# A change to a kernel

A Trainium2 kernel in Tile. Each change is traced through the code before it is run; then its result is given, and at the end why.

## The inputs

From the reference program:

~~~python
kernel_name = 'mk_hybrid_d2_jaxref_r8_71ad12'
~~~

The reference program's inputs, by name, type and shape:

~~~text
L0_attn_a_hidden_states: float32 [1, 2048, 128]
L0_attn_a_Wq: float32 [128, 128]
L0_attn_a_bq: float32 [128]
L0_attn_a_Wk: float32 [128, 128]
L0_attn_a_bk: float32 [128]
L0_attn_a_Wv: float32 [128, 128]
L0_attn_a_bv: float32 [128]
L0_attn_a_Wo: float32 [128, 128]
L0_attn_a_bo: float32 [128]
L0_attn_b_Wi: float32 [128, 128]
L0_attn_b_Wp: float32 [128, 128]
L0_attn_b_palette: float32 [128, 16, 16]
L0_attn_b_W1: float32 [17, 64]
L0_attn_b_b1: float32 [64]
L0_attn_b_W2: float32 [64, 64]
L0_attn_b_b2: float32 [64]
L0_attn_b_Wc: float32 [64, 2]
L0_attn_b_bc: float32 [2]
L0_attn_b_Wm: float32 [64, 1]
L0_attn_b_bm: float32 [1]
L0_attn_b_Wo: float32 [1, 128, 128]
L0_ffn_w_shared_in: float32 [128, 256]
L0_ffn_w_shared_out: float32 [128, 128]
L0_ffn_w1_shared: float32 [128, 256]
L0_ffn_w2: float32 [8, 128, 128]
L0_ffn_w_gate: float32 [128, 8]
L0_ffn_gate_bias: float32 [8]
L1_attn_a_wq: float32 [128, 128]
L1_attn_a_wk: float32 [128, 128]
L1_attn_a_wv: float32 [128, 128]
L1_attn_a_wo: float32 [128, 128]
L1_attn_b_q_w: float32 [128, 128]
L1_attn_b_k_w: float32 [128, 128]
L1_attn_b_v_w: float32 [128, 128]
L1_attn_b_o_w: float32 [128, 128]
L1_attn_b_cs_w1: float32 [32, 128]
L1_attn_b_cs_b1: float32 [32]
L1_attn_b_cs_w2: float32 [16, 32]
L1_attn_b_cs_b2: float32 [16]
L1_attn_b_decay_params: float32 [16, 8]
L1_ffn_gate_w: float32 [8, 128]
L1_ffn_expert_bias: float32 [8]
L1_ffn_w_up: float32 [8, 176, 128]
L1_ffn_w_down: float32 [8, 128, 176]
L1_ffn_shared_w_up: float32 [176, 128]
L1_ffn_shared_w_down: float32 [128, 176]
~~~

## The kernel

This version passes the check below. Parts that the changes do not touch are left out, as marked.

~~~python
import math
from contextlib import ExitStack
import concourse.bass as bass
import concourse.tile as tile
from concourse import mybir
from concourse._compat import with_exitstack
F32 = mybir.dt.float32
BF16 = mybir.dt.bfloat16
U32 = mybir.dt.uint32
I32 = mybir.dt.int32
AF = mybir.ActivationFunctionType
ALU = mybir.AluOpType
AX = mybir.AxisListType
PSUM = bass.MemoryType.PSUM
DRAM = bass.MemoryType.DRAM
P = 128
T = 2048
NT = T // P
TILES = [1, 2, 2, 2, 2, 2, 2, 2, 1]
NG = len(TILES)
FIRST = [sum(TILES[:g]) for g in range(NG)]
W = max(TILES) * P
BANK = 512
HEADS, HD = 16, 8
E = 8
TOPK = 15
HID1 = 176
HC = HID1 // 2
PAL = 16
MASKED = -1.0e30
LOWEST = -3.0e38
class Recorder:
    ENGINES = {"vector": "DVE", "scalar": "ACT", "tensor": "PE", "gpsimd": "POOL", "sync": "SP"}
    HOP = 0.12
    AHEAD = 5000
    TABLES = {"Exp": 1, "Gelu": 2, "Silu": 3, "Sigmoid": 4, "Sqrt": 5, "Tanh": (1, 2, 4)}
    class Proxy:
        def __init__(self, rec, name):
            self.rec, self.name = rec, name
        def __getattr__(self, method):
            return lambda *a, **k: self.rec.add(self.name, method, a, k)
    def __init__(self, nc):
        self.nc, self.ops, self.urgent = nc, [], False
        self.kinds, self.masks = {}, {}
        for name in self.ENGINES:
            setattr(self, name, self.Proxy(self, name))
    class View:
        def __init__(self, ap, buf):
            self.ap, self.buf = ap, buf
            self.shape, self.dtype = ap.shape, ap.dtype
        def __getitem__(self, key):
            return Recorder.View(self.ap[key], self.buf)
        def __getattr__(self, name):
            return lambda *a, **k: Recorder.View(getattr(self.ap, name)(*a, **k), self.buf)
        def placed(self):
            tile = self.buf["kind"]["tiles"][self.buf["slot"]]
            if self.buf["slot"] == 0:
                return self.ap
            if tile.dtype != self.ap.dtype:
                tile = tile.bitcast(self.ap.dtype)
            return bass.AP(tile.tensor, self.ap.offset, [list(d) for d in self.ap.ap])
    def buffer(self, tag, shape, dt, bufs, pool, strict=False):
        if tag not in self.kinds:
            tiles = [pool.tile(shape, dt, tag=f"{tag}{i}", name=f"{tag}{i}") for i in range(bufs)]
            self.kinds[tag] = dict(tag=tag, tiles=tiles, strict=strict)
        kind = self.kinds[tag]
        tile = kind["tiles"][0]
        whole = tile[tuple(slice(None) for _ in tile.shape)]
        return self.View(whole, dict(kind=kind, slot=None))
    def add(self, engine, method, args, kw):
        self.ops.append(
            dict(
                engine=self.ENGINES[engine], proxy=engine, method=method, args=list(args), kw=kw,
                index=len(self.ops), urgent=self.urgent, deps=set(),
            )
        )
    def views(self, op):
        for n, a in [(f"arg{i}", a) for i, a in enumerate(op["args"])] + list(op["kw"].items()):
            if n == "in_offset":
                a = a[0]
            if isinstance(a, (self.View, bass.AP)):
                yield n in ("out", "arg0", "accum_out"), a
    def lifetimes(self):
        for op in self.ops:
            op["views"] = list(self.views(op))
            op["bufs"] = []
            for _, a in op["views"]:
                if isinstance(a, self.View) and not any(a.buf is b for b in op["bufs"]):
                    op["bufs"].append(a.buf)
        for kind in self.kinds.values():
            kind.update(turn=[], next=0, early=0, slots=[dict(buf=None, free=0.0) for _ in kind["tiles"]])
        for op in self.ops:
            for b in op["bufs"]:
                if b.get("slot") is None and "first" not in b:
                    b.update(first=op["index"], left=0, early=False, end=0.0)
                    b["kind"]["turn"].append(b)
                if "first" in b:
                    b["last"] = op["index"]
                    b["left"] += 1
        for kind in self.kinds.values():
            marks = sorted([(b["first"], 1) for b in kind["turn"]] + [(b["last"] + 0.5, -1) for b in kind["turn"]])
            live = kind["most"] = 0
            for _, step in marks:
                live += step
                kind["most"] = max(kind["most"], live)
            if kind["most"] > len(kind["tiles"]):
                raise ValueError(f"too few buffers of {kind['tag']}: {kind['most']}")
    def room(self, op):
        at, taken = 0.0, []
        for b in op["bufs"]:
            if b["slot"] is not None:
                at = max(at, b.get("from", 0.0))
                continue
            kind = b["kind"]
            if kind["turn"][kind["next"]] is not b:
                if kind["early"] >= len(kind["tiles"]) - kind["most"]:
                    return None
                if op["index"] > self.oldest + self.AHEAD:
                    return None
                if kind["strict"]:
                    if not b["wants"] <= self.gone:
                        return None
                    for c in b["with"]:
                        k = c["kind"]
                        if c["slot"] is None and k is not kind and k["turn"][k["next"]] is not c:
                            if k["early"] >= len(k["tiles"]) - k["most"] or all(s["buf"] for s in k["slots"]):
                                return None
            free = [s for s in kind["slots"] if s["buf"] is None and not any(s is t for t in taken)]
            if not free:
                return None
            s = min(free, key=lambda s: s["free"])
            taken.append(s)
            at = max(at, s["free"])
        return at
    def take(self, op, end):
        for b in op["bufs"]:
            kind = b["kind"]
            if b["slot"] is None:
                free = [i for i, s in enumerate(kind["slots"]) if s["buf"] is None]
                b["slot"] = min(free, key=lambda i: kind["slots"][i]["free"])
                slot = kind["slots"][b["slot"]]
                slot["buf"], b["from"] = b, slot["free"]
                if kind["turn"][kind["next"]] is not b:
                    b["early"] = True
                    kind["early"] += 1
                while kind["next"] < len(kind["turn"]) and kind["turn"][kind["next"]]["slot"] is not None:
                    passed = kind["turn"][kind["next"]]
                    if passed["early"]:
                        passed["early"] = False
                        kind["early"] -= 1
                    kind["next"] += 1
            if "first" not in b:
                continue
            b["left"] -= 1
            b["end"] = max(b["end"], end)
            if not b["left"]:
                slot = kind["slots"][b["slot"]]
                slot["buf"], slot["free"] = None, b["end"] + self.HOP
                if b["early"]:
                    b["early"] = False
                    kind["early"] -= 1
    def region(self, a):
        ap, of = (a.ap, id(a.buf)) if isinstance(a, self.View) else (a, a.tensor.name)
        t = ap.tensor
        size = mybir.dt.size(ap.dtype)
        dims = [list(d) for d in ap.ap]
        key = (of, ap.offset, size, tuple(map(tuple, dims)))
        if key not in self.masks:
            space = str(t._space) if hasattr(t, "_space") else bass.MemoryType.DRAM
            if bass.MemoryType.PSUM in space:
                bits = 1
            elif "SB" in space:
                row = dims[0][0]
                offs = {ap.offset % row * size}
                for stride, n in dims[1:]:
                    if stride:
                        offs = {o + i * stride * size for o in offs for i in range(n)}
                bits = 0
                for o in offs:
                    bits |= 1 << (o // 4)
            else:
                lo = ap.offset
                hi = lo + sum(s * (n - 1) for s, n in dims)
                lo, hi = lo // 64, hi // 64
                bits = ((1 << (hi - lo + 1)) - 1) << lo
            self.masks[key] = (of, bits)
        return self.masks[key]
    def depend(self):
        seen = {}
        for op in self.ops:
            writes = [a for out, a in op["views"] if out]
            reads = [a for out, a in op["views"] if not out]
            op["busy"], op["done"] = self.cost(op, writes, reads)
            if op["method"] == "matmul" and not op["kw"].get("start"):
                reads.append(writes[0])
            for ap in reads:
                name, bits = self.region(ap)
                wr, rd = seen.setdefault(name, ([], []))
                op["deps"].update(w[0] for w in wr if w[1] & bits)
                rd.append([op["index"], bits])
            for ap in writes:
                name, bits = self.region(ap)
                for entries in seen.setdefault(name, ([], [])):
                    for e in entries:
                        if e[1] & bits:
                            op["deps"].add(e[0])
                            e[1] &= ~bits
                    entries[:] = [e for e in entries if e[1]]
                seen[name][0].append([op["index"], bits])
            op["deps"].discard(op["index"])
    def cost(self, op, writes, reads):
        def count(a):
            n = 1
            for d in list(a.ap.ap if isinstance(a, self.View) else a.ap)[1:]:
                n *= d[1]
            return n
        e, m, kw = op["engine"], op["method"], op["kw"]
        n = max(count(a) for a in writes + reads) if m == "tensor_reduce" else max(map(count, writes))
        if "dma" in m:
            busy = {"POOL": 0.6, "SP": 0.1, "ACT": 0.1}[e]
            if m == "indirect_dma_start":
                return 1.0, 3.0
            size = 4.0 * n * 128
            return busy, 2.4 + size / 150e3
        if e == "PE":
            if m == "transpose":
                return (0.40, 0.55) if mybir.dt.size(reads[0].dtype) == 4 else (0.3, 0.45)
            if mybir.dt.size(reads[0].dtype) == 4:
                busy = 0.3 + n * 2.2e-3
            else:
                busy = 0.15 + n * 0.75e-3
            return busy, busy + 0.15
        if e == "ACT":
            busy = 0.14 + n * 0.9e-3
            return busy, busy + 0.1
        if e == "POOL":
            busy = 0.1 + n * 2.4e-3
            if op["args"][-1:] == (ALU.pow,):
                busy = 1.0 + n * 0.01
            return busy, busy + 0.1
        if m == "tensor_tensor_scan":
            busy = 0.06 + n * 2.1e-3
        elif m == "reciprocal":
            busy = 0.06 + n * 6.4e-3
        elif m in ("max", "max_index", "match_replace"):
            busy = 0.08 + max(map(count, reads + writes)) * 1.05e-3
        elif m == "bn_stats":
            busy = 0.06 + count(reads[0]) * 1.1e-3
        else:
            busy = 0.06 + n * 1.1e-3
        return busy, busy + 0.13
    def table(self, op):
        if op["method"] != "activation":
            return None
        for a in list(op["args"]) + list(op["kw"].values()):
            name = getattr(a, "name", None)
            if name in self.TABLES:
                return self.TABLES[name]
        return None
    def schedule(self):
        self.lifetimes()
        self.depend()
        ops = self.ops
        after = [[] for _ in ops]
        left = [len(o["deps"]) for o in ops]
        for o in ops:
            for d in o["deps"]:
                after[d].append(o["index"])
        own = {}
        for o in ops:
            for b in o["bufs"]:
                own.setdefault(id(b), set()).add(o["index"])
        for o in ops:
            for b in o["bufs"]:
                if not b["kind"]["strict"]:
                    continue
                mine, start = own[id(b)], b["first"]
                stack, wants = list(o["deps"]), b.setdefault("wants", set())
                while stack:
                    d = stack.pop()
                    if d < start:
                        wants.add(d)
                    elif d not in mine:
                        stack.extend(ops[d]["deps"])
                b.setdefault("with", []).extend(c for c in o["bufs"] if c is not b and c["slot"] is None)
        self.gone, self.oldest = set(), 0
        start_at = [0.0] * len(ops)
        ready = {e: [] for e in self.ENGINES.values()}
        free = dict.fromkeys(ready, 0.0)
        for o in ops:
            if not left[o["index"]]:
                ready[o["engine"]].append(o["index"])
        order, current = [], None
        while any(ready.values()):
            best = None
            begins = {}
            for engine, r in ready.items():
                for i in r:
                    t = self.room(ops[i])
                    if t is None:
                        continue
                    t = begins[i] = max(t, start_at[i], free[engine])
                    if best is None or t < best[0]:
                        best = (t, engine)
            at, engine = best
            can = [i for i in ready[engine] if begins.get(i, 1e18) <= at + 1e-9]
            def rank(i):
                o = ops[i]
                key = i - (10**7 if o["urgent"] else 0)
                if engine == "ACT":
                    t = self.table(o)
                    if t is not None and current is not None:
                        fits = current in t if isinstance(t, tuple) else t == current
                        if not fits and at - start_at[i] < 12.0:
                            key += 10**6
                return key
            i = min(can, key=rank)
            o = ops[i]
            ready[engine].remove(i)
            self.gone.add(i)
            while self.oldest in self.gone:
                self.oldest += 1
            begin = at
            if engine == "ACT":
                t = self.table(o)
                if t is not None and not (current in t if isinstance(t, tuple) else t == current):
                    current = t[0] if isinstance(t, tuple) else t
                    begin += 1.3
            free[engine] = begin + o["busy"]
            self.take(o, begin + o["done"])
            order.append((begin, len(order), i))
            for j in after[i]:
                q = ops[j]
                t = begin + o["done"] + (self.HOP if q["engine"] != engine else 0.0)
                start_at[j] = max(start_at[j], t)
                left[j] -= 1
                if not left[j]:
                    ready[q["engine"]].append(j)
        if len(order) < len(ops):
            raise ValueError("the schedule stands still")
        self.span = max(t + ops[i]["done"] for t, _, i in order)
        return [ops[i] for _, _, i in sorted(order)]
    def issue(self):
        order = self.schedule()
        self.ops = []
        real = lambda a: a.placed() if isinstance(a, self.View) else a
        for o in order:
            args = [real(a) for a in o["args"]]
            kw = {
                k: bass.IndirectOffsetOnAxis(ap=real(a[0]), axis=a[1]) if k == "in_offset" and a else real(a)
                for k, a in o["kw"].items()
            }
            getattr(getattr(self.nc, o["proxy"]), o["method"])(*args, **kw)
@with_exitstack
def hybrid_kernel(ctx: ExitStack, tc: tile.TileContext, ins: dict, out: bass.AP):
    nc = Recorder(tc.nc)
    hold = ctx.enter_context(tc.tile_pool(name="hold", bufs=1))
    psum = ctx.enter_context(tc.tile_pool(name="psum", bufs=1, space=PSUM))
    dram = ctx.enter_context(tc.tile_pool(name="dram", bufs=1, space=DRAM))
    def turn(tag, shape, dt, bufs, pool):
        return nc.buffer(tag, shape, dt, bufs, pool)
    def bank(name):
        return nc.buffer("bank", [P, BANK], F32, 4, psum, strict=True)
    def tw(name, width=W):
        return turn("tw", [P, W], F32, 18, hold)[:, :width]
    def t2k(name):
        return turn("t2k", [P, 512], F32, 6, hold)
    def t4k(name):
        return turn("t4k", [P, 1024], F32, 5, hold)
    def t8k(name):
        return turn("t8k", [P, T], F32, 4, hold)
    def small(shape, name, dt=F32, bufs=3):
        return turn(name, shape, dt, bufs, hold)
    def keep(shape, name, dt=F32):
        b = turn(name, shape, dt, 1, hold)
        b.buf["slot"] = 0
        return b
    xs = keep([P, NT, P], "x")
    x = []
    for g in range(NG):
        xg = xs[:, FIRST[g] : FIRST[g] + TILES[g], :]
        nc.sync.dma_start(
            out=xg, in_=ins["x"][FIRST[g] * P : (FIRST[g] + TILES[g]) * P, :].rearrange("(j p) c -> p j c", p=P)
        )
        x.append(xg)
    loaded = {}
    CAST = ("m_up", "m_down")
    def w(name):
        if name not in loaded:
            src = ins[name]
            t = keep(list(src.shape), name, BF16 if name in CAST else F32)
            queue = nc.gpsimd if name in CAST else nc.sync
            queue.dma_start(out=t, in_=src)
            loaded[name] = t
        return loaded[name]
    names = """ident i8 bounds
        a_wq a_wk a_wv a_bq a_bk a_bv ones_blk col a_wo a_bo
        f_in f_gate f_gbias f_w2 f_out
        b_wi b_wp b_pal b_wo b_w1 b_w1d b_b1 b_w2 b_b2 b_wcm b_bcm gmask keep kneg tpos i16
        l_wq l_wk l_wv l_wo
        m_gate m_bias m_up m_down m_sup m_sdown
        d_wq d_wk d_wv d_w1 d_b1 d_w2 d_b2 d_decay d_wo"""
    for name in names.split():
        w(name)
    ident, i8 = w("ident"), w("i8")
    identb = keep([P, P], "identb", BF16)
    nc.vector.tensor_copy(identb, ident)
    mhalf = keep([P, W // P], "mhalf", F32)
    nc.gpsimd.memset(mhalf, -0.5)
    ones = keep([P, W], "ones", F32)
    nc.gpsimd.memset(ones, 1.0)
    def add_to_x(g, pt):
        nc.vector.tensor_tensor(
            x[g], x[g], pt[:, : TILES[g] * P].rearrange("p (j c) -> p j c", c=P), ALU.add
        )
    def normed_T(g):
        n = TILES[g]
        st = small([P, W // P, 6], "ln_st")[:, :n]
        mv = small([P, W // P, 2], "ln_mv")[:, :n]
        rstd = small([P, W // P], "ln_rstd")[:, :n]
        xn = tw("ln_xn", n * P).rearrange("p (j c) -> p j c", c=P)
        for j in range(n):
            nc.vector.bn_stats(out=st[:, j, :], in_=x[g][:, j, :])
# ... lines 424 to 432 left out
    def transposed(src, name, dst=None):
        n = src.shape[1]
        pt = bank(f"{name}_ps")
        for j in range(n):
            nc.tensor.transpose(pt[:, j * P : (j + 1) * P], src[:, j, :], ident)
        dst = tw(name, n * P) if dst is None else dst
        nc.scalar.copy(dst, pt[:, : n * P])
        return dst
    def project(name, xnT, lhsT):
        pt = bank(f"{name}_ps")[:, : xnT.shape[1]]
        nc.tensor.matmul(pt, lhsT=lhsT, rhs=xnT, start=True, stop=True)
        return pt
    def out_product(g, name, src, weight):
        py = bank(f"{name}_ps")
        for j in range(TILES[g]):
            c = slice(j * P, (j + 1) * P)
            nc.tensor.matmul(py[:, c], lhsT=src[:, c], rhs=weight, start=True, stop=True)
        add_to_x(g, py)
    def router_logits(name, xnT, weight):
        n = xnT.shape[1] // P
        pl = bank(f"{name}_ps")
        for j in range(n):
            nc.tensor.matmul(
                pl[:, j * E : (j + 1) * E], lhsT=xnT[:, j * P : (j + 1) * P], rhs=weight, start=True, stop=True
            )
        return pl[:, : n * E].rearrange("p (j e) -> p j e", e=E)
    def top2(vals):
# ... lines 460 to 466 left out
            nc.vector.max(out=mx[:, j, :], in_=vals[:, j, :])
            nc.vector.max_index(out=ix[:, j, :], in_max=mx[:, j, :], in_values=vals[:, j, :])
        nc.vector.tensor_copy(ixf, ix[:, :, 0:2])
        for s in range(2):
            nc.vector.tensor_tensor(
                oh[:, s],
                i8.unsqueeze(1).to_broadcast([P, n, E]),
                ixf[:, :, s : s + 1].to_broadcast([P, n, E]),
                ALU.is_equal,
            )
        nc.vector.tensor_tensor(hot, oh[:, 0], oh[:, 1], ALU.add)
        return hot
    NQ, TB = 4, 8
    BR, ROW = 19, 34
    RP = 32
    RING = RP // NQ * (NQ * ROW + TB)
    DS = 18
    BW = 36
    BIG, TINY = 3.0e38, 1.0e-18
    NBLK = T // TB
    CAP = 10.0 / 0.9
    rows = keep([P, RING], "da_rows")
    outs = keep([P, 2 * RP * DS], "da_outs")
    peak = keep([P, 1], "da_peak")
    carry = keep([P, HD], "da_carry")
    bounds = turn("da_bounds", [P, 2 * NQ * BW], F32, 1, psum)
    state_ps = turn("da_state", [P, BANK], F32, 1, psum)
    ktok_dram = dram.tile([T, P], F32, tag="da_ktok", name="da_ktok")
    nc.gpsimd.memset(rows, 0.0)
    nc.gpsimd.memset(outs, 0.0)
    nc.vector.memset(peak, 0.0)
    nc.vector.memset(carry, 0.0)
    nc.vector.tensor_copy(bounds, w("bounds"))
    def start_of(pair):
        return (pair % RP) * ROW + TB * ((pair % RP) // NQ)
    def strided(t, base, *dims):
        ap = t.ap[:, base : base + 1]
        ap = bass.AP(ap.tensor, ap.offset, [list(ap.ap[0])] + [list(d) for d in dims])
        return nc.View(ap, t.buf)
    nc.gpsimd.memset(strided(rows, 0, (NQ * ROW + TB, RP // NQ), (ROW, NQ)), -BIG)
    delta = {}
    def delta_qkv(g):
        _, xnT = normed_T(g)
        res = {}
        for nm in ("q", "k", "v"):
            pt = project(f"da_{nm}", xnT, w(f"a_w{nm}"))
            t = tw(f"da_{nm}", TILES[g] * P)
            nc.scalar.activation(t, pt, AF.Identity, bias=w(f"a_b{nm}"), scale=1.0)
            res[nm] = t
        for nm in ("k", "q"):
            t = res[nm]
            sq = tw("da_sq", TILES[g] * P)
            nc.gpsimd.tensor_tensor(sq, t, t, ALU.mult)
            pt = project("da_ss", sq, w("ones_blk"))
            n = tw("da_n", TILES[g] * P)
            nc.vector.tensor_scalar(n, pt, 1e-24, None, ALU.max)
            nc.scalar.activation(n, n, AF.Sqrt)
            nc.vector.reciprocal(n, n)
            nc.gpsimd.tensor_tensor(t, t, n, ALU.mult)
        return res
    def delta_prepare(g):
        d = delta_qkv(g)
        k, v = d["k"], d["v"]
        ev = lambda t: t.rearrange("p (n i) -> p n i", i=2)[:, :, 0]
        od = lambda t: t.rearrange("p (n i) -> p n i", i=2)[:, :, 1]
        n = TILES[g] * P
        NP = n // 2
        pr = tw("da_pp", NP)
        nc.gpsimd.tensor_tensor(pr, ev(k), od(k), ALU.mult)
        pa = bank("da_aps")[:, :NP]
        nc.tensor.matmul(pa, lhsT=w("ones_blk"), rhs=pr, start=True, stop=True)
        a, lo = tw("da_a", NP), tw("da_lo", NP)
        nc.scalar.activation(lo, pa, AF.Abs, scale=0.9)
# ... lines 540 to 542 left out
        nc.vector.reciprocal(ia, a)
        bound = small([P, W // 2], "da_bound", bufs=3)[:, :NP]
        nc.scalar.activation(bound, ia, AF.Abs)
        ke, kl, ks, vl = (small([P, W], f"da_{nm}", bufs=3)[:, :n] for nm in ("ke", "kl", "ks", "vl"))
        nc.scalar.copy(ev(ke), ev(k))
        nc.scalar.activation(ev(kl), ev(k), AF.Copy, scale=0.9)
# ... lines 549 to 555 left out
        kd = tw("da_kd", n).rearrange("p (j c) -> p j c", c=P)
        pt = bank("da_ktps")[:, :n]
        for j in range(TILES[g]):
            nc.tensor.transpose(pt[:, j * P : (j + 1) * P], ks[:, j * P : (j + 1) * P], ident)
        nc.scalar.copy(kd, pt.rearrange("p (j c) -> p j c", c=P))
        nc.sync.dma_start(
            out=ktok_dram[FIRST[g] * P : FIRST[g] * P + n, :].rearrange("(j p) c -> p j c", p=P), in_=kd
        )
        q = small([P, W], "da_q", bufs=3)[:, :n]
        nc.gpsimd.tensor_copy(q, d["q"])
        d.update(q=q, ke=ke, kl=kl, ks=ks, vl=vl, bound=bound, dc=small([P, W], "da_dc", bufs=2)[:, :n])
        delta[g] = d
    def of(name, b, n=1):
        parts, at = [], 0
        while n > 0 and b < NBLK:
            g = group_of[b // 16]
            i = b - FIRST[g] * 16
            m = min(n, TILES[g] * 16 - i)
            parts.append((delta[g][name][:, i * TB : (i + m) * TB], at * TB))
            at, b, n = at + m, b + m, n - m
        return parts
    coefs = {}
    group_of = [g for g in range(NG) for _ in range(TILES[g])]
    kbs = [keep([P, 16, P], f"da_kb{i}") for i in range(2)]
    for kb in kbs:
        nc.gpsimd.memset(kb, 0.0)
    def delta_tokens(r):
        kb = kbs[r % 2]
        for q in range(4):
            for i in range(4):
                nc.sync.dma_start(
                    out=kb[32 * q + TB * i : 32 * q + TB * (i + 1)].rearrange("p (n i) c -> p n i c", i=4)[
                        :, :, i, 32 * q : 32 * (q + 1)
                    ],
                    in_=ktok_dram[r * P : (r + 1) * P, 32 * q : 32 * (q + 1)].rearrange(
                        "(n i t) c -> t n i c", n=4, i=4
                    )[:, :, i, :],
                )
# ... lines 594 to 639 left out
    def delta_r(b, pr):
        (vl, _), = of("vl", b)
        dst = strided(rows, start_of(NQ * b) + 1, (ROW, NQ), (BR, 2))
        if pr is None:
            nc.vector.tensor_copy(dst, vl.rearrange("p (q j) -> p q j", j=2))
        else:
            nc.vector.tensor_tensor(
                dst, vl.rearrange("p (q j) -> p q j", j=2), pr.rearrange("p (q j) -> p q j", j=2), ALU.subtract
            )
# ... lines 649 to 723 left out
    def delta_project(g, po):
        o = tw("da_o", TILES[g] * P)
        nc.vector.tensor_scalar(o, po, 0.9, -1.0, ALU.mult, ALU.max)
        nc.vector.tensor_scalar(o, o, 1.0, None, ALU.min)
        py = bank("da_yps")
        for j in range(TILES[g]):
            c = slice(j * P, (j + 1) * P)
            nc.tensor.matmul(py[:, c], lhsT=o[:, c], rhs=w("a_wo"), start=True, stop=False)
            nc.tensor.matmul(py[:, c], lhsT=ones[0:1, :P], rhs=w("a_bo"), start=False, stop=True)
        add_to_x(g, py)
# ... lines 734 to 786 left out
        _, xnT = normed_T(g)
# ... lines 788 to 818 left out
    table = dram.tile([T, P], F32, tag="b_table", name="b_table")
    drow = dram.tile([T, TOPK], F32, tag="b_drow", name="b_drow")
    PT = keep([P, T], "b_PT")
# ... lines 822 to 830 left out
        _, xnT = normed_T(g)
        n, t0 = TILES[g], FIRST[g]
        half = P // 2
# ... lines 834 to 839 left out
        for key in (False, True):
# ... lines 841 to 872 left out
    def palette_select(g, i, IT, InT):
        n = (i + 1) * P
        c = slice((i - FIRST[g]) * P, (i - FIRST[g] + 1) * P)
        L = t8k("b_L")
# ... lines 877 to 905 left out
            nc.vector.tensor_tensor(sel, sel, w("keep").unsqueeze(2).to_broadcast([P, TOPK, P]), ALU.mult)
# ... lines 907 to 956 left out
    def palette_sample(zb, py):
# ... lines 958 to 980 left out
        A = t2k("b_A")
# ... lines 982 to 996 left out
        AT = t2k("b_AT")
# ... lines 998 to 1000 left out
    def palette_attention(g):
        IT, InT = palette_keys(g)
        zbs = []
        for j in range(TILES[g]):
            i = FIRST[g] + j
            zbs.append(palette_mlp(i, palette_select(g, i, IT, InT)))
        py = bank("b_yps")
        for j in range(TILES[g]):
            palette_sample(zbs[j], py[:, j * P : (j + 1) * P])
        add_to_x(g, py)
    last_l = {}
    def linear_attention(g):
        _, xnT = normed_T(g)
# ... lines 1014 to 1051 left out
    def sigmoid_ffn(g):
# ... lines 1053 to 1061 left out
        for e in range(E):
# ... lines 1063 to 1069 left out
            for c in range(2):
                m = 2 * e + c
                pu = bank("mf_ups")[:HC, :n]
                nc.tensor.matmul(
                    pu, lhsT=w("m_up")[:, m * HC : (m + 1) * HC], rhs=xeT, start=True, stop=True
                )
                r = tw("mf_r").bitcast(BF16)[:HC, :n]
# ... lines 1077 to 1079 left out
        for c in range(2):
            pu = bank("mf_sps")[:, :n]
            nc.tensor.matmul(pu[:HC], lhsT=w("m_sup")[:, c * HC : (c + 1) * HC], rhs=xnT, start=True, stop=True)
            r = tw("mf_sh", n)
            nc.scalar.activation(r[:HC], pu[:HC], AF.Relu)
            nc.gpsimd.tensor_tensor(r[:HC], r[:HC], r[:HC], ALU.mult)
            sh.append(r)
        py = bank("mf_yps")
        for j in range(nt):
            t = slice(j * P, (j + 1) * P)
            for c in range(2):
                nc.tensor.matmul(
                    py[:, t], lhsT=sh[c][:HC, t], rhs=w("m_sdown")[:, c, :], start=(c == 0), stop=False
                )
            for m in range(2 * E):
                nc.tensor.matmul(
                    py[:, t], lhsT=hs[m // 8][:, m % 8, t], rhs=w("m_down")[:, m, :], start=False, stop=(m == 2 * E - 1)
                )
        add_to_x(g, py)
    base = keep([P, 1], "de_base")
    nc.scalar.activation(base, w("d_decay"), AF.Sigmoid)
    last_d = {}
    def decay_attention(g):
        _, xnT = normed_T(g)
        n = TILES[g] * P
        qk = []
        for nm in ("q", "k"):
            t = tw(f"de_{nm}", n)
            nc.scalar.copy(t, project(f"de_{nm}", xnT, w(f"d_w{nm}")))
            qk.append(t)
        q, k = qk
        pt = bank("de_cps")[:, :n]
        nc.tensor.matmul(pt[:32], lhsT=w("d_w1"), rhs=xnT, start=True, stop=True)
        cs = tw("de_cs", n)[:32]
        nc.scalar.activation(cs, pt[:32], AF.Tanh, bias=w("d_b1"), scale=1.0)
# ... lines 1115 to 1117 left out
        nc.vector.tensor_scalar(lam, lam, base, None, ALU.mult)
        nc.vector.tensor_scalar(lam, lam, 0.0, 0.9995, ALU.max, ALU.min)
        prods = [t4k("la_pr").rearrange("p (e w) -> p e w", w=W)[:, :, :n] for _ in range(2)]
        last = small([P, HD], "de_last")
        for f in range(HD):
# ... lines 1123 to 1126 left out
            nc.vector.tensor_tensor_scan(
                out=s, data0=lam, data1=kv, initial=last_d[f] if g else 0.0, op0=ALU.mult, op1=ALU.add
            )
            nc.scalar.copy(last[:, f : f + 1], s[:, n - 1 : n])
            last_d[f] = last[:, f : f + 1]
            nc.gpsimd.tensor_tensor(prods[f // 4][:, f % 4, :], q, s, ALU.mult)
        py = bank("de_yps")
        for j in range(TILES[g]):
            c = slice(j * P, (j + 1) * P)
# ... lines 1136 to 1140 left out
    def layers(g):
        softmax_ffn(g)
        palette_attention(g)
        softmax_ffn(g)
        linear_attention(g)
        sigmoid_ffn(g)
        decay_attention(g)
        sigmoid_ffn(g)
        t0 = FIRST[g] * P
        nc.sync.dma_start(
            out=out[t0 : t0 + TILES[g] * P, :].rearrange("(j p) c -> p j c", p=P), in_=x[g]
        )
    delta_prepare(0)
    for g in range(NG):
        if g + 1 < NG:
            delta_prepare(g + 1)
        delta_chain(g)
        delta_output(g)
        layers(g)
    def issue():
        with tc.manual_schedule():
            nc.issue()
    nc.vector.tensor_scalar(peak, peak, CAP, None, ALU.is_gt)
    pt = bank("da_cps")
    nc.tensor.matmul(pt[:1, :1], lhsT=peak, rhs=ones[:, 0:1], start=True, stop=True)
    over = keep([1, 1], "da_over", I32)
    nc.vector.tensor_copy(over, pt[:1, :1])
    issue()
    with tc.If(tc.nc.values_load(over.ap[0:1, 0:1], min_val=0, max_val=P) > 0):
        nc.vector.memset(carry, 0.0)
        for g in range(NG):
            t0 = FIRST[g] * P
            nc.sync.dma_start(
                out=x[g], in_=ins["x"][t0 : t0 + TILES[g] * P, :].rearrange("(j p) c -> p j c", p=P)
            )
            capped_attention(g)
            layers(g)
        issue()
def _layout(np, inp):
    f32 = np.float32
    def per_row(v):
        return np.broadcast_to(v, (P, v.shape[0]))
    a, b, f = "L0_attn_a_", "L0_attn_b_", "L0_ffn_"
    la, de, m = "L1_attn_a_", "L1_attn_b_", "L1_ffn_"
    d = {"x": inp[a + "hidden_states"].reshape(T, P)}
    for n in "qkv":
        d[f"a_w{n}"] = inp[f"{a}W{n}"].T
        d[f"a_b{n}"] = inp[f"{a}b{n}"].reshape(P, 1)
    d["a_wo"] = inp[a + "Wo"].T
    d["a_bo"] = inp[a + "bo"].reshape(1, P)
    d["f_in"] = np.concatenate([inp[f + "w_shared_in"], inp[f + "w1_shared"]], axis=1)
    d["f_out"] = inp[f + "w_shared_out"]
    d["f_w2"] = inp[f + "w2"].transpose(1, 0, 2).reshape(P, E * P)
    d["f_gate"] = inp[f + "w_gate"]
    d["f_gbias"] = per_row(inp[f + "gate_bias"])
    d["b_wi"], d["b_wp"] = inp[b + "Wi"], inp[b + "Wp"]
# ... lines 1197 to 1206 left out
    def spread(wt):
        v = wt.reshape(P, HEADS, HD).transpose(0, 2, 1)
        return np.broadcast_to(v[:, :, :, None], (P, HD, HEADS, HD)).reshape(P, HD, P)
# ... lines 1210 to 1226 left out
    d["m_sdown"] = inp[m + "shared_w_down"].T.reshape(2, HC, P).transpose(1, 0, 2)
    d["ident"] = np.eye(P, dtype=f32)
    head = np.arange(P) // HD
    col = np.arange(P) % HD
    same = head[:, None] == head[None, :]
    d["ones_blk"] = same.astype(f32)
    d["col"] = np.stack([same & (col[None, :] == i) for i in range(HD)], axis=1).astype(f32)
    bounds = np.full((2, 4, 36), -3.0e38, f32)
    for q in range(4):
        bounds[:, q, 0] = 0.0
        bounds[:, q, [10 + 2 * q, 11 + 2 * q]] = -1.0
    d["bounds"] = per_row(bounds.reshape(-1))
    d["i8"] = per_row(np.arange(E, dtype=f32))
    d["i16"] = per_row(np.arange(PAL, dtype=f32))
    d["tpos"] = np.arange(T, dtype=f32).reshape(NT, P).T
    keep = np.arange(TOPK)[None, :] <= np.arange(P)[:, None]
    d["keep"] = keep.astype(f32)
    d["kneg"] = np.where(keep, f32(0), f32(MASKED))
    blk = np.arange(8 * TOPK) // TOPK
    rows = np.concatenate([blk, np.arange(8)])
    d["gmask"] = np.tile((rows[:, None] == blk[None, :]).astype(f32), (1, 4))
    half = P // 2
    freq = f32(1.0) / f32(10000.0) ** (np.arange(half, dtype=f32) / f32(half))
    ang = np.arange(T, dtype=f32)[:, None] * freq[None, :].astype(f32)
    for n, v in (("b_cos", np.cos(ang)), ("b_sin", np.sin(ang))):
        d[n] = v.astype(f32).reshape(NT, P, half).transpose(1, 0, 2)
    return {k: np.ascontiguousarray(v) for k, v in d.items()}
def kernel(**inputs):
    import numpy as np
    import concourse.bacc as bacc
    from concourse.bass_utils import run_bass_kernel_spmd
    arrays = _layout(np, {k: np.asarray(v) for k, v in inputs.items()})
    nc = bacc.Bacc("TRN2", target_bir_lowering=False, num_devices=1)
    aps = {
        n: nc.dram_tensor(f"in_{n}", v.shape, mybir.dt.from_np(v.dtype), kind="ExternalInput").ap()
        for n, v in arrays.items()
    }
    out = nc.dram_tensor("out_x", (T, P), F32, kind="ExternalOutput").ap()
# ... lines 1265 to 1269 left out
~~~

## The check

Each version is built for the chip and then run in the instruction-level simulator with its race detector on. The run must end, and the outputs must be finite and agree with the reference within bounds. A version can fail by a data race, a semaphore race, a deadlock, NaN or inf, wrong values, a read of memory that it has not written, or a refusal by the build. The simulator fills memory that was never written with NaN and refuses most reads of bytes that still belong to an earlier tile. Tile gives a tile its slot at its first write; tiles of one tag take their slots in the order in which the code first writes them, while other ready work may be reordered; a deadlock over slots is found when the kernel is built. The race detector takes semaphore waits and drains, with what follows from them, as order. Queue order serves between TensorE's matmuls and transposes, except in the row-tile case below; on another engine it does not order a compute instruction's write after an earlier compute instruction's read, whatever the distance. It also counts as data races, when nothing orders them, two engines on one PSUM bank and 32-partition quadrant, reads included; two matmuls from different row tiles of one tiling mode into one bank and quadrant; and two Pool instructions in which different Q7 cores both read or both write the same 16 partitions, the cores being counted from each operand's start partition. A wait on an engine's compute instruction covers its earlier compute instructions. Most reads of SBUF or PSUM bytes last written under another tensor's name are refused, padding included.

## Change 1, to the kernel above

~~~diff
--- before.py
+++ after.py
@@ -32,6 +32,8 @@
 class Recorder:
     ENGINES = {"vector": "DVE", "scalar": "ACT", "tensor": "PE", "gpsimd": "POOL", "sync": "SP"}
     HOP = 0.12
+    SPAN, FULL = 3.4, 3500
+    ONE = 0.21
     AHEAD = 5000
     TABLES = {"Exp": 1, "Gelu": 2, "Silu": 3, "Sigmoid": 4, "Sqrt": 5, "Tanh": (1, 2, 4)}
     class Proxy:
@@ -41,6 +43,7 @@
             return lambda *a, **k: self.rec.add(self.name, method, a, k)
     def __init__(self, nc):
         self.nc, self.ops, self.urgent = nc, [], False
+        self.filler = None
         self.kinds, self.masks = {}, {}
         for name in self.ENGINES:
             setattr(self, name, self.Proxy(self, name))
@@ -217,38 +220,42 @@
         e, m, kw = op["engine"], op["method"], op["kw"]
         n = max(count(a) for a in writes + reads) if m == "tensor_reduce" else max(map(count, writes))
         if "dma" in m:
+            if m == "indirect_dma_start":
+                return 0.97, 3.0
             busy = {"POOL": 0.6, "SP": 0.1, "ACT": 0.1}[e]
-            if m == "indirect_dma_start":
-                return 1.0, 3.0
-            size = 4.0 * n * 128
-            return busy, 2.4 + size / 150e3
+            return busy, 2.4 + 4.0 * n * 128 / 150e3
         if e == "PE":
-            if m == "transpose":
-                return (0.40, 0.55) if mybir.dt.size(reads[0].dtype) == 4 else (0.3, 0.45)
-            if mybir.dt.size(reads[0].dtype) == 4:
-                busy = 0.3 + n * 2.2e-3
-            else:
-                busy = 0.15 + n * 0.75e-3
-            return busy, busy + 0.15
+            single = mybir.dt.size(reads[0].dtype) == 4
+            busy = max(0.112, n * 0.84e-3) if single else max(0.056, n * 0.42e-3)
+            if single and m == "matmul":
+                busy *= 2
+            return busy, busy + 0.16
         if e == "ACT":
-            busy = 0.14 + n * 0.9e-3
+            gelu = self.table(op) == self.TABLES["Gelu"]
+            busy = 0.07 + n * (1.0e-3 if gelu else 0.8e-3)
             return busy, busy + 0.1
         if e == "POOL":
-            busy = 0.1 + n * 2.4e-3
             if op["args"][-1:] == (ALU.pow,):
-                busy = 1.0 + n * 0.01
-            return busy, busy + 0.1
+                busy = 0.45 + n * 0.12
+            elif m == "tensor_scalar" and n > 8:
+                busy = 0.1 + n * 3.75e-3
+            else:
+                busy = 0.07 + n * 2.35e-3
+            return busy, busy + 0.05
+        half = all(mybir.dt.size(a.dtype) == 2 for a in writes + reads)
         if m == "tensor_tensor_scan":
-            busy = 0.06 + n * 2.1e-3
+            busy = 0.06 + n * 2.35e-3
         elif m == "reciprocal":
-            busy = 0.06 + n * 6.4e-3
+            busy = n * 6.4e-3
         elif m in ("max", "max_index", "match_replace"):
             busy = 0.08 + max(map(count, reads + writes)) * 1.05e-3
         elif m == "bn_stats":
             busy = 0.06 + count(reads[0]) * 1.1e-3
+        elif m == "scalar_tensor_tensor":
+            busy = 0.13 + n * 1.08e-3
         else:
-            busy = 0.06 + n * 1.1e-3
-        return busy, busy + 0.13
+            busy = 0.065 + n * (0.53e-3 if half else 1.08e-3)
+        return busy, busy + 0.085
     def table(self, op):
         if op["method"] != "activation":
             return None
@@ -257,6 +264,45 @@
             if name in self.TABLES:
                 return self.TABLES[name]
         return None
+    def columns(self, o):
+        a = o["kw"].get("rhs", o["args"][1] if len(o["args"]) > 1 else None)
+        ap = a.ap if isinstance(a, self.View) else a
+        dims = [d[1] for d in ap.ap]
+        n = dims[0] / 128
+        for d in dims[1:]:
+            n *= d
+        if mybir.dt.size(ap.dtype) == 4:
+            n *= 4 if o["method"] == "matmul" else 2
+        return n
+    def fill(self, begin, idle):
+        if self.filler is None or self.filler["quiet"].buf["slot"] is None:
+            return []
+        while self.recent and self.recent[0][0] < begin - self.SPAN:
+            self.recent.pop(0)
+        lack = self.FULL - sum(c for _, c in self.recent)
+        out = []
+        t = idle
+        quiet = self.filler["quiet"]
+        while lack > 0 and len(out) < 8:
+            where = None
+            q = quiet.buf
+            if q["slot"] is not None and not self.pending:
+                t0, where = max(t, q["end"]), quiet
+            free = [s for s in self.kinds["bank"]["slots"] if s["buf"] is None and s["free"] <= begin]
+            if free:
+                f = min(free, key=lambda f: f["free"])
+                if where is None or f["free"] < t0:
+                    t0 = max(t, f["free"])
+                    where = self.kinds["bank"]["tiles"][self.kinds["bank"]["slots"].index(f)]
+            if where is None or t0 + self.ONE > begin + (0.15 if not out and lack > 0.25 * self.FULL else 0.0):
+                break
+            if where is not quiet:
+                f["free"] = t0 + self.ONE + 0.2
+            out.append((t0, where))
+            self.recent.append((t0, self.filler["columns"]))
+            lack -= self.filler["columns"]
+            t = t0 + self.ONE
+        return out
     def schedule(self):
         self.lifetimes()
         self.depend()
@@ -291,6 +337,7 @@
             if not left[o["index"]]:
                 ready[o["engine"]].append(o["index"])
         order, current = [], None
+        self.recent, self.pending = [], False
         while any(ready.values()):
             best = None
             begins = {}
@@ -326,25 +373,41 @@
                 if t is not None and not (current in t if isinstance(t, tuple) else t == current):
                     current = t[0] if isinstance(t, tuple) else t
                     begin += 1.3
+            if engine == "PE":
+                for t, where in self.fill(begin, free[engine]):
+                    order.append((t, len(order), where))
+                    begin = max(begin, t + self.ONE)
+                self.recent.append((begin, self.columns(o)))
             free[engine] = begin + o["busy"]
+            o["begin"] = begin
             self.take(o, begin + o["done"])
+            if self.filler and any(b is self.filler["quiet"].buf for b in o["bufs"]):
+                self.pending = engine == "PE" and self.filler["quiet"].buf["left"] > 0
             order.append((begin, len(order), i))
             for j in after[i]:
                 q = ops[j]
-                t = begin + o["done"] + (self.HOP if q["engine"] != engine else 0.0)
+                t = begin + o["done"] + (self.HOP if q["engine"] != engine else 0.03)
                 start_at[j] = max(start_at[j], t)
                 left[j] -= 1
                 if not left[j]:
                     ready[q["engine"]].append(j)
-        if len(order) < len(ops):
+        if sum(isinstance(i, int) for _, _, i in order) < len(ops):
             raise ValueError("the schedule stands still")
-        self.span = max(t + ops[i]["done"] for t, _, i in order)
-        return [ops[i] for _, _, i in sorted(order)]
+        return [ops[i] if isinstance(i, int) else i for _, _, i in sorted(order, key=lambda e: e[:2])]
     def issue(self):
         order = self.schedule()
-        self.ops = []
+        self.ops, self.masks = [], {}
         real = lambda a: a.placed() if isinstance(a, self.View) else a
         for o in order:
+            if not isinstance(o, dict):
+                sums = isinstance(o, self.View)
+                f = self.filler
+                at = real(o)[:, f["from"] : f["from"] + f["columns"]] if sums else o[:, : f["columns"]]
+                self.nc.tensor.matmul(
+                    at, lhsT=real(f["zeros"])[:, :P], rhs=real(f["zeros"]), start=not sums, stop=True,
+                    skip_group_check=True,
+                )
+                continue
             args = [real(a) for a in o["args"]]
             kw = {
                 k: bass.IndirectOffsetOnAxis(ap=real(a[0]), axis=a[1]) if k == "in_offset" and a else real(a)
@@ -393,7 +456,7 @@
             queue.dma_start(out=t, in_=src)
             loaded[name] = t
         return loaded[name]
-    names = """ident i8 bounds
+    names = """ident i8
         a_wq a_wk a_wv a_bq a_bk a_bv ones_blk col a_wo a_bo
         f_in f_gate f_gbias f_w2 f_out
         b_wi b_wp b_pal b_wo b_w1 b_w1d b_b1 b_w2 b_b2 b_wcm b_bcm gmask keep kneg tpos i16
@@ -491,12 +554,18 @@
     carry = keep([P, HD], "da_carry")
     bounds = turn("da_bounds", [P, 2 * NQ * BW], F32, 1, psum)
     state_ps = turn("da_state", [P, BANK], F32, 1, psum)
+    zeros = keep([P, 480], "zeros", BF16)
+    nc.gpsimd.memset(zeros, 0.0)
+    nc.tensor.matmul(state_ps[:, 32:], lhsT=zeros[:, :P], rhs=zeros, start=True, stop=True, skip_group_check=True)
+    nc.filler = dict(zeros=zeros, columns=480, quiet=state_ps, **{"from": 32})
     ktok_dram = dram.tile([T, P], F32, tag="da_ktok", name="da_ktok")
     nc.gpsimd.memset(rows, 0.0)
     nc.gpsimd.memset(outs, 0.0)
     nc.vector.memset(peak, 0.0)
     nc.vector.memset(carry, 0.0)
-    nc.vector.tensor_copy(bounds, w("bounds"))
+    first = t2k("da_bounds0")[:, : 2 * NQ * BW]
+    nc.sync.dma_start(out=first, in_=ins["bounds"])
+    nc.vector.tensor_copy(bounds, first)
     def start_of(pair):
         return (pair % RP) * ROW + TB * ((pair % RP) // NQ)
     def strided(t, base, *dims):
@@ -1166,6 +1235,7 @@
     over = keep([1, 1], "da_over", I32)
     nc.vector.tensor_copy(over, pt[:1, :1])
     issue()
+    nc.filler = None
     with tc.If(tc.nc.values_load(over.ap[0:1, 0:1], min_val=0, max_val=P) > 0):
         nc.vector.memset(carry, 0.0)
         for g in range(NG):
~~~

### Trace

1. The hunks, in order.
- Constants `SPAN, FULL = 3.4, 3500`, `ONE = 0.21`; `self.filler = None`.
- `cost`: new timing numbers. They alter the issue order and the slot choice of the kinds with several buffers.
- New `columns` and `fill`: filler matmuls into a free `bank` slot or into `state_ps`.
- `schedule`: `recent`, `pending`, fillers in `order`, same-engine hop 0.03, sort by `e[:2]`.
- `issue`: `masks` reset; a filler becomes `self.nc.tensor.matmul` on zeros, `start=not sums`.
- `names`: `bounds` is dropped from the resident weights.
- New `zeros` [128, 480] bf16, a Pool memset, a seed matmul into `state_ps[:, 32:]`; `bounds` staged through a `t2k` buffer.
- `nc.filler = None` before the `If` block.

2. Seed matmul, operands. `lhsT=zeros[:, :P]` is [128, 128] bf16 and `rhs=zeros` is [128, 480] bf16, both in SBUF. The output is columns 32..511 of an fp32 PSUM tile: 480 columns, bytes 128..2047, inside one bank. `zeros` is written by `nc.gpsimd.memset(zeros, 0.0)` under its own name; `depend` gives the matmul a read-after-write edge on it, and Tile adds the wait. SBUF grows by 960 B and loses the 1152 B `bounds` weight (288 × 4), so it shrinks. PSUM keeps its tiles. The build has no new ground for refusal in the printed lines.

3. Does any filler read `zeros` before the memset? `fill` returns `[]` while `quiet.buf["slot"] is None`. The slot is set in `take` of the first op on `state_ps`. No printed line touches `state_ps` between its `turn` and the seed matmul, and `region` gives every PSUM access `bits = 1`, so all later state ops depend on the seed. `fill` runs before `take`, so the seed gets no filler. Later fillers have `t = idle = free["PE"]`, after the seed's begin, and the sort puts them after both seed and memset. Closed by the first line of `fill`.

4. Does the seed's `start=True` harm the state? The Trainium skill, page "PSUM — Partial Sum Buffer", states that a first matmul clears the written-bits of the whole bank on the quadrants it writes, leaves unwritten data alone, and sets the bits of its own columns. After the seed, columns 32..511 hold 0 with bits set, and columns 0..31 have bits clear. The seed precedes every state op (step 3), so no open group is cut. A first state matmul overwrites its columns whether it carries `start` or not.

5. Quiet fillers. `sums` is true for the `View`, so `at = real(o)[:, 32:512]`, `start=False`, `stop=True`. `placed()` returns `self.ap` for slot 0, the whole [128, 512] tile. By the same page, a matmul without the first flag clears nothing, adds where the bit is set and overwrites where it is clear, and the last flag has no effect.
- Columns 0..31 are never addressed.
- Where bits in 32..511 are set, the filler adds 0 × 0 to data that the seed or a state matmul wrote.
- If a state matmul with `start=True` clears the bits, the next filler writes 0 over 32..511. That harms only data kept past column 32.
The lines that use `state_ps` in `delta_state` are left out; the printed lines show no use of those columns. The seed wrote them first, so nothing unwritten is accumulated onto.

6. Can a quiet filler meet a VectorE or ScalarE access of the state bank? `pending` is true after a PE op on the state with uses left, which blocks quiet fillers between a state matmul and its evacuation. The seed sets it true as well, so the earliest fillers are of the bank kind. After a non-PE op, `t0 = max(t, q["end"])` puts the filler later in the issue order than that op. The filler's operand belongs to the tile `da_state0`, so Tile sees it and serializes same-bank pairs of two engines within one tensor. A later reader is made to wait for the filler in the same way. The `bounds` tile is a separate tile, hence a separate bank.

7. Bank fillers, which do clear and overwrite: `o[:, :480]` with `start=True`. Is a live result ever hit? A slot qualifies only with `s["buf"] is None and s["free"] <= begin`. `take` sets `buf` to None when `left` reaches 0, with `free = b["end"] + HOP`, later than the begin of every op of the old tenant. `t0 = max(t, f["free"])` therefore sorts the filler after all of them.
- The next tenant: after the filler, `f["free"] = t0 + 0.41`. An op scheduled later sees that value in `room`, so its begin exceeds `t0`.
- The current PE op, whose `room` ran earlier: `begin = max(begin, t + ONE)` moves it behind the fillers. If its `take` picks the same slot, `from = t0 + 0.41` holds back the followers.

8. The loop by hand, with `idle = 10.0`, `begin = 10.5`, `lack = 3500`, a slot free since 9.0 and the quiet tile pending.
- Trip 1: `t0 = 10.0`, 10.21 ≤ 10.65, placed; that slot's `free` becomes 10.41; `lack` 3020; `t = 10.21`.
- Trip 2, with another slot free since 9.5: `t0 = 10.21`, 10.42 ≤ 10.5, placed.
- Trip 3: `t0 = 10.42`, 10.63 > 10.5, break.
Where `where` is the quiet view, `t0` is bound; where `where is None`, the `or` short-circuits before `t0` is read. `where is not quiet` implies `f` was bound on that trip. `slots.index(f)` compares dicts by value and can return an equal slot; that slot is also empty with the same `free`. Its `free` is then not raised, which step 9 examines.

9. The equal-slot case. Equal `free` values arise for unused slots at 0.0. `min` returns the first minimal element and `index` returns the first equal one, so both name the same slot. The mismatch cannot arise.

10. Does a tenant depend on the bit state left in its bank? The printed groups open with `start=True`, among them `project`, `out_product`, `delta_project`, and `start=(c == 0)` in `sigmoid_ffn`. A filler never falls inside a tenancy (step 7), so these groups are intact. All fillers span 128 rows, and PE matmuls start and end in program order by the Trainium skill's page "TensorE: Matmul & The Clock Gate". A filler following a narrower matmul of the old tenant comes after that tenant's reader, for which Tile makes it wait.

11. `bounds` staging. `first` is 288 columns of a [128, 512] `t2k` slot; `ins["bounds"]` is [128, 288] fp32, so the SP queue needs no cast. The DMA writes exactly what `tensor_copy(bounds, first)` reads, with an edge in `depend`. The copy stores fp32 into PSUM, a legal width. The buffer lives for two adjacent ops at the head of the program, so `most` for `t2k` does not rise. A remaining `w("bounds")` in omitted lines would load lazily.

12. New costs and the sort. Each dependant starts after `begin + done + hop`, all positive, so the sorted order still respects every edge, and slot reuse follows `free`. `columns` finds `rhs` for matmuls and `args[1]` for transposes. `len(order)` is unique, so `e[:2]` never compares tiles. `masks = {}` only drops a cache. In the second `issue`, `filler` is None and `fill` returns at once.

13. Weighing. No printed line yields a certain fault. The riskiest new access is the bank filler with `start=True`, closed by `s["buf"] is None and s["free"] <= begin` together with `begin = max(begin, t + self.ONE)`. Next is the quiet filler over columns 32..511, closed by the seed and `start=not sums`, provided the omitted state code stays within columns 0..31. A standstill of the reordered schedule is possible but not shown. The version should pass.

Verdict before the run: it passes the check (chance of passing: 77 in 100).

### Result

The version passed the check. It also gave the right result on a Trainium2 chip.

## Why change 1 passed

A near version read memory that it had not written, or went out of bounds:

~~~text
RuntimeError: Attempt to read data for sbuf tensor zeros0_125 (id: 66) accessed memory that's uninitialized
~~~

From that version to this one:

~~~diff
--- before.py
+++ after.py
@@ -276,5 +276,5 @@
         return n
     def fill(self, begin, idle):
-        if self.filler is None:
+        if self.filler is None or self.filler["quiet"].buf["slot"] is None:
             return []
         while self.recent and self.recent[0][0] < begin - self.SPAN:
@@ -557,5 +557,5 @@
     zeros = keep([P, 480], "zeros", BF16)
     nc.gpsimd.memset(zeros, 0.0)
-    nc.tensor.matmul(state_ps, lhsT=w("ident"), rhs=xs[:, :4, :].rearrange("p j c -> p (j c)"), start=True, stop=True)
+    nc.tensor.matmul(state_ps[:, 32:], lhsT=zeros[:, :P], rhs=zeros, start=True, stop=True, skip_group_check=True)
     nc.filler = dict(zeros=zeros, columns=480, quiet=state_ps, **{"from": 32})
     ktok_dram = dram.tile([T, P], F32, tag="da_ktok", name="da_ktok")
~~~

Fillers are not entries of `self.ops`, so `depend` gives them no edge on `nc.gpsimd.memset(zeros, 0.0)`. Only their place in the sorted `order` puts them after it. The deciding rule comes from the code: a filler must be issued after the memset, or Tile has no earlier write to make it wait on.

Two lines secure this. The seed matmul reads `zeros`, so it is scheduled after the memset. `fill` returns `[]` while `self.filler["quiet"].buf["slot"] is None`, and the seed's `take` first sets that slot. Each later filler has `t0` at or after `free["PE"]`, which lies past the seed's begin.

The near version had neither line. Its seed read `ident` and `xs`, and `fill` ran for the first PE op with `idle` 0.0 and bank slots free at 0.0, so `t0` was 0.0. The memset queues on Pool behind the `m_up` and `m_down` loads at 0.6 each, so it begins at 1.2 or later. The sort placed fillers ahead of it, which matches the message that `zeros0_125` was read uninitialized. The message does not name the reader, but in that version the fillers are the only printed instructions that read `zeros`, and the first of them goes to a bank slot because the slot of `state_ps` is not yet set. A version with only one of the two lines: not run.

The trace in hindsight. Steps 2 and 3 decided the case: step 2 found the seed's read of `zeros` and step 3 the guard in `fill`, the two lines that the near version lacked. Step 13 ranked the bank filler's overwrite as the riskiest access and left out this read, where the near version broke. Steps 4 and 5 rested on the left-out lines that use `state_ps` for the use of columns 32..511; step 10 covered only the printed groups. The right results in the simulator and on the chip show that the fillers spoiled no state value and that the reordered schedule did not stand still.

To carry over. When a scheduler inserts instructions that bypass its own dependency pass, find the earliest time at which one can be placed and check that the write of each operand it reads is issued before that point.
